# AdaLN transformer block: causal attention with seven-product projections, then top-2 experts

A Trainium2 kernel in Tile, and a series of changes to it. Each change is traced through the code, then its result is given.

The kernel walks sixteen groups `G`, four batch blocks `b` of four head groups `g`, and in each group runs four heads `u`. The Q, K, V and output projections are done with seven block products instead of eight by the generator `seven`, whose products go to PSUM banks of tag "w" (three slots) and whose temporaries are SBUF tiles of pool `att`. `weave` and `by_turns` interleave these generators with scores and attention, and `tc.manual_schedule(engines={ENG.PE})` keeps TensorE in exactly the order of the code; the other engines are ordered by tracked tile dependencies and by slots. After attention each block is normalised again and routed, with token rows placed in the DRAM tile `xs`, which has been zeroed piece by piece before. A last phase runs the shared experts block by block and the chosen experts over tiles of 128 rows, and adds the results to the residual `xres`.

## The inputs

The reference program's inputs, by name, type and shape:

~~~text
L0_attn_x: float32 [4, 512, 512]
L0_attn_Wq: float32 [512, 2048]
L0_attn_bq: float32 [2048]
L0_attn_Wk: float32 [512, 2048]
L0_attn_bk: float32 [2048]
L0_attn_Wv: float32 [512, 2048]
L0_attn_bv: float32 [2048]
L0_attn_Wo: float32 [2048, 512]
L0_attn_bo: float32 [512]
L0_ffn_gate_weight: float32 [8, 512]
L0_ffn_w_gate: float32 [8, 352, 512]
L0_ffn_w_up: float32 [8, 352, 512]
L0_ffn_w_down: float32 [8, 512, 352]
L0_ffn_sw_gate: float32 [704, 512]
L0_ffn_sw_up: float32 [704, 512]
L0_ffn_sw_down: float32 [512, 704]
L0_c: float32 [4, 512]
L0_wmod: float32 [512, 3072]
~~~

## The kernel

This version passes the check below. Parts that the changes do not touch are left out, as marked.

~~~python
from contextlib import ExitStack
import concourse.bass as bass
import concourse.tile as tile
from concourse import mybir
from concourse._compat import with_exitstack
from concourse.masks import make_causal_mask, make_identity
F32 = mybir.dt.float32
AF = mybir.ActivationFunctionType
ALU = mybir.AluOpType
AX = mybir.AxisListType
PSUM = bass.MemoryType.PSUM
P = 128
B, S, D = 4, 512, 512
H, DH = 16, 128
NE, F, NSH = 8, 352, 2
NC = D // P
NTB = S // P
GH = 4
NG = H // GH
HW = S // 2
QT = S // H
FCH = [(0, 128), (128, 128), (256, 96)]
FS = NSH * F
SCH = [(i * P, min(P, FS - i * P)) for i in range(-(-FS // P))]
EW = 2 * NC * F + len(FCH) * D
SW = 2 * NC * FS + len(SCH) * D
EGU = 2 * NC * F
TOPK = 2
CAP = B * S
NT = TOPK * B * S // P + NE - 1
NFILL = 9
NROW = NE * CAP + (NE - 1) * P
I32 = mybir.dt.int32
MASKED = -3.0e38
EPS = 1e-5
SA, CA, GA, SB, CB, GB = range(6)
@with_exitstack
def adaln_block_kernel(
    ctx: ExitStack,
    tc: tile.TileContext,
# ... lines 41 to 47 left out
    bv: bass.AP,
    bo: bass.AP,
    cond: bass.AP,
    wmod: bass.AP,
# ... lines 52 to 55 left out
):
    nc = tc.nc
    qscale = DH**-0.5
    ENG = mybir.EngineType
    const = ctx.enter_context(tc.tile_pool(name="const", bufs=1))
    psum = ctx.enter_context(tc.tile_pool(name="psum", bufs=2, space=PSUM))
    small = ctx.enter_context(tc.tile_pool(name="small", bufs=4))
    work = ctx.enter_context(tc.tile_pool(name="work", bufs=2))
    banks = ExitStack()
    attention = True
    psum2 = banks.enter_context(tc.tile_pool(name="psum2", bufs=1, space=PSUM))
    def bank(tag, name):
        if tag in ("ps", "pt"):
            return psum.tile([P, 512], F32, tag=tag, name=name)
        bufs = {"w": 3, "po": 1}.get(tag) if attention else 2
        return psum2.tile([P, 512], F32, tag=tag, bufs=bufs, name=name)
    ident = const.tile([P, P], F32, name="ident")
    make_identity(nc, ident)
    cmask = const.tile([P, P], F32, name="cmask")
    make_causal_mask(nc, cmask, mask_val=MASKED)
    ones = const.tile([P, P], F32, name="ones")
    nc.gpsimd.memset(ones, 1.0)
    before = const.tile([P, P], F32, name="before")
    nc.gpsimd.affine_select(
        out=before,
        in_=ones,
        compare_op=ALU.is_gt,
        fill=0.0,
        base=0,
        pattern=[[1, P]],
        channel_multiplier=-1,
    )
    rank = const.tile([P, NE], F32, name="rank")
    slot0 = const.tile([P, NE], F32, name="slot0")
    full = const.tile([P, B * NTB], F32, name="full")
    ltri = const.tile([P, NE, NE], F32, name="ltri")
    tileno = const.tile([P, NT], F32, name="tileno")
# ... lines 93 to 101 left out
    nothing = const.tile([P, P], F32, name="nothing")
    nc.gpsimd.memset(nothing, 0.0)
    dram = ctx.enter_context(tc.tile_pool(name="dram", bufs=1, space=bass.MemoryType.DRAM))
    xs = dram.tile([NROW, D], F32, name="xs")
    ys = dram.tile([NT * P, D], F32, name="ys")
    cT = const.tile([P, NC, B], F32, name="cT")
    nc.sync.dma_start(out=cT, in_=cond)
    bqT = const.tile([P, H], F32, name="bqT")
    bkT = const.tile([P, H], F32, name="bkT")
    bvT = const.tile([P, H], F32, name="bvT")
    gwT = const.tile([P, NC, NE], F32, name="gwT")
    mod = const.tile([P, 2, NC, B], F32, name="mod")
    hots = [const.tile([P, B * NTB, NE], F32, name=f"hots_{k}") for k in range(TOPK)]
    cw = [const.tile([P, B * NTB], F32, name=f"cw_{k}") for k in range(TOPK)]
    slots = [const.tile([P, B * NTB], I32, name=f"slots_{k}") for k in range(TOPK)]
    at = const.tile([P, B * NTB, NE], F32, name="at")
    seen = const.tile([P, B * NTB + 1, NE], F32, name="seen")
    nc.gpsimd.memset(seen[:, 0, :], 0.0)
    xr = dram.tile([B - 1, P, NTB * D], F32, name="xr")
    h2 = dram.tile([B, P, NC * S], F32, name="h2")
    xres = {}
    mod_rows = dram.tile([6, B, D], F32, name="mod_rows")
    cs = small.tile([P, NC, B], F32, tag="cs", bufs=1, name="cs")
    nc.scalar.activation(cs, cT, AF.Silu)
    def load_wmod(pool, tag, sec):
        wm = pool.tile([P, NC, D], F32, tag=tag, bufs=2 if tag == "kT" else 1, name=f"wm_{sec}")
        nc.sync.dma_start(
            out=wm,
            in_=wmod[:, sec * D : (sec + 1) * D].rearrange("(c p) n -> p c n", p=P),
        )
        return wm
    def modulate(sec, wm):
        pm = bank("ps", f"pm_{sec}")[:B, :]
        for c in range(NC):
            nc.tensor.matmul(
                pm, lhsT=cs[:, c, :], rhs=wm[:, c, :], start=(c == 0), stop=(c == NC - 1)
            )
        row = work.tile([B, D], F32, tag="gy", name=f"row_{sec}")
        if sec in (CA, CB):
            nc.vector.tensor_scalar_add(row, pm, 1.0)
        elif sec in (SA, SB):
            nc.vector.tensor_copy(row, pm)
        else:
            sgn = work.tile([B, D], F32, tag="gy", name=f"sgn_{sec}")
            nc.vector.tensor_scalar(sgn, pm, 0.0, 2.0, op0=ALU.is_ge, op1=ALU.mult)
            nc.vector.tensor_scalar_mul(row, pm, -1.0)
            nc.vector.tensor_max(row, row, pm)
            nc.vector.tensor_scalar_max(row, row, 0.25)
            nc.vector.tensor_scalar_add(sgn, sgn, -1.0)
            nc.vector.tensor_mul(row, row, sgn)
        if sec in (SA, CA):
            pt = bank("pt", f"pmt_{sec}")
            for c in range(NC):
                nc.tensor.transpose(
                    pt[:, c * B : (c + 1) * B], row[:, c * P : (c + 1) * P], ident[:B, :B]
                )
            nc.vector.tensor_copy(
                mod[:, sec].rearrange("p c b -> p (c b)"), pt[:, : NC * B]
            )
        else:
            nc.sync.dma_start(out=mod_rows[sec], in_=row)
    def spread(dst, sec, b=None):
        if b is None:
            src = mod_rows[sec].unsqueeze(0).to_broadcast([P, B, D])
        else:
            src = mod_rows[sec, b : b + 1, :].to_broadcast([P, D])
        nc.sync.dma_start(out=dst, in_=src)
    right = ExitStack()
    left = ExitStack()
    h2s = {}
    def normed(b, n):
        if n == 1:
            src = xh = late["first"]
        else:
            src = xres[b]
            xh = work.tile([P, NTB, D], F32, tag="xh", bufs=1, name=f"xh_{n}_{b}")
        mv = small.tile([P, NTB, 2], F32, tag="mv", name=f"mv_{n}_{b}")
        for t in range(NTB):
            st = small.tile([P, 6], F32, tag="st", name=f"st_{n}_{b}_{t}")
            nc.vector.bn_stats(st, src[:, t, :])
            nc.vector.bn_aggr(mv[:, t, :], st)
        rstd = small.tile([P, NTB], F32, tag="rstd", name=f"rstd_{n}_{b}")
        nc.vector.tensor_scalar_add(rstd, mv[:, :, 1], EPS)
        nc.vector.reciprocal(rstd, rstd)
        nc.scalar.activation(rstd, rstd, AF.Sqrt)
        for t in range(NTB):
# ... lines 188 to 196 left out
    def turned_block(b, n, xh, c):
        pt = bank("pt", f"pln_{n}_{b}_{c}")
        for t in range(NTB):
            nc.tensor.transpose(
                pt[:, t * P : (t + 1) * P], xh[:, t, c * P : (c + 1) * P], ident
            )
        return pt
    def turn(b, c, xh, dst):
        pt = turned_block(b, 1, xh, c)
        kh, c2 = divmod(c, 2)
        nc.vector.tensor_scalar(
            dst[:, 2 * kh : 2 * kh + 2, c2, :],
            pt.rearrange("p (s w) -> p s w", s=2),
            mod[:, CA, c, b : b + 1],
            mod[:, SA, c, b : b + 1],
            op0=ALU.mult,
            op1=ALU.add,
        )
    def by_rows(b, xh):
        rows = [
            work.tile([P, D], F32, tag=f"rows{k}", bufs=1, name=f"rows{k}_{b}")
            for k in range(2)
        ]
        spread(rows[0], CB, b)
        spread(rows[1], SB, b)
        for t in range(NTB):
            nc.vector.tensor_mul(xh[:, t, :], xh[:, t, :], rows[0])
            nc.gpsimd.tensor_add(xh[:, t, :], xh[:, t, :], rows[1])
    def bc(a):
        return a.unsqueeze(2).to_broadcast([P, NTB, NE])
    def route(b, xh):
        def t8(tag):
            return small.tile([P, NTB, NE], F32, tag=tag, bufs=2, name=f"{tag}_{b}")
        def t1(tag):
            return small.tile([P, NTB], F32, tag=tag, bufs=2, name=f"{tag}_{b}")
        sc, red = t8("sc"), t1("red")
        hTs = {}
        def logits(c):
            pl = bank("w" if attention else "po", f"prt_{b}_{c}")[:, : NTB * NE]
            for t in range(NTB):
                nc.tensor.matmul(
# ... lines 238 to 244 left out
            if c == 0:
                nc.vector.tensor_copy(sc, pl)
            else:
                nc.vector.tensor_add(sc, sc, pl)
        for c in range(NC):
            pt = turned_block(b, 2, xh, c)
            if b + 1 < B:
                hTs[c] = work.tile([P, S], F32, tag="gy", name=f"hT_{b}_{c}")
# ... lines 253 to 268 left out
        def top(k):
            best, first = t1(f"m{k}"), t1(f"f{k}")
            hot = hots[k][:, blks, :]
            nc.vector.tensor_reduce(best, sc, AX.X, ALU.max)
            nc.vector.tensor_tensor(hot, sc, bc(best), ALU.is_equal)
            nc.vector.tensor_tensor(
                hot, hot, rank.unsqueeze(1).to_broadcast([P, NTB, NE]), ALU.mult
            )
            nc.vector.tensor_reduce(first, hot, AX.X, ALU.max)
            nc.vector.tensor_tensor(hot, hot, bc(first), ALU.is_equal)
            return best, hot
# ... lines 280 to 330 left out
    def plan_tiles(shp):
        def t(tag, *dims, dt=F32):
            return shp.tile([P, *dims], dt, tag=tag, name=tag)
        def over(a, n):
            return a.unsqueeze(1).to_broadcast([P, n, a.shape[1]])
        def each(a, n):
            return a.unsqueeze(2).to_broadcast([P, a.shape[1], n])
        pn = bank("pt", "pn")[:, :NE]
        nc.tensor.matmul(pn, lhsT=ones, rhs=seen[:, B * NTB, :], start=True, stop=True)
        count = t("count", NE)
        nc.vector.tensor_copy(count, pn)
        begun = t("begun", NE, B * NTB)
        nc.vector.tensor_tensor(
            begun, each(count, B * NTB), over(full, NE), ALU.is_gt
        )
        tiles = t("tiles", NE)
        nc.vector.tensor_reduce(tiles, begun, AX.X, ALU.add)
        upto = t("upto", NE, NE)
        nc.vector.tensor_tensor(upto, ltri, over(tiles, NE), ALU.mult)
        ends = t("ends", NE)
        nc.vector.tensor_reduce(ends, upto, AX.X, ALU.add)
        past = t("past", NT, NE)
        nc.vector.tensor_tensor(past, each(tileno, NE), over(ends, NT), ALU.is_ge)
        which = t("which", NT)
        nc.vector.tensor_reduce(which, past, AX.X, ALU.add)
        nc.vector.tensor_scalar_min(which, which, float(NE - 1))
        expert_of = t("expert_of", NT, dt=I32)
        nc.vector.tensor_copy(expert_of, which)
        step = t("step", NE)
        nc.vector.tensor_scalar(
            step, tiles, float(-P), float(CAP), op0=ALU.mult, op1=ALU.add
        )
        nc.vector.tensor_tensor(past, past, over(step, NT), ALU.mult)
        nc.vector.tensor_reduce(which, past, AX.X, ALU.add)
        nc.vector.scalar_tensor_tensor(
            which, tileno, float(P), which, op0=ALU.mult, op1=ALU.add
        )
        row_of = t("row_of", NT, dt=I32)
# ... lines 369 to 374 left out
        nc.vector.tensor_add(at, at, over(move, B * NTB))
        rows = []
        for k in range(TOPK):
            mine, row, found = t("mine", B * NTB, NE), t("row", B * NTB), t(f"rows{k}", B * NTB, dt=I32)
            nc.vector.tensor_mul(mine, hots[k], at)
            nc.vector.tensor_reduce(row, mine, AX.X, ALU.add)
            nc.vector.tensor_copy(found, row)
            rows.append(found)
        return expert_of, row_of, rows
    PROD = [(0, 0), (1, 2), (6, 3), (3, 6), (4, 1), (5, 5), (2, 4)]
    def sums_of_a(eng, w):
        eng.tensor_add(w[:, 4], w[:, 2], w[:, 3])
        eng.tensor_sub(w[:, 2], w[:, 0], w[:, 2])
        eng.tensor_sub(w[:, 5], w[:, 4], w[:, 0])
        eng.tensor_sub(w[:, 6], w[:, 1], w[:, 5])
    def sums_of_b(eng, w):
        eng.tensor_sub(w[:, 4], w[:, 3], w[:, 1])
        eng.tensor_sub(w[:, 1], w[:, 1], w[:, 0])
        eng.tensor_sub(w[:, 5], w[:, 3], w[:, 1])
        eng.tensor_sub(w[:, 6], w[:, 5], w[:, 2])
    att = left.enter_context(tc.tile_pool(name="att", bufs=2))
    wts = right.enter_context(tc.tile_pool(name="wts", bufs=2, side="right"))
    def seven(name, n, mm, take):
        def product(k):
            w = bank("w", f"w{k}_{name}")[:, :n]
            mm(k - 1, w)
            return w
        def tmp(k):
            return att.tile(
                [P, n], F32, tag=f"{k}_{n}", bufs=1, name=f"{k}_{name}"
            )
        p1, u2, u3 = (tmp(k) for k in ("p1", "u2", "u3"))
        p5 = tmp("p5") if "p5" in take else None
        take["p1"](p1, product(1))
        yield
        take["u2"](u2, product(6), p1)
        yield
        take["u3"](u3, product(7), u2)
        yield
        w5 = product(5)
        if "p5" in take:
            take["p5"](p5, w5)
        take["22"](p5 if "p5" in take else w5, u3)
        u4 = None
        if "u4" in take:
            u4 = tmp("u4")
            take["u4"](u4, p5 if "p5" in take else w5, u2)
        yield
        take["21"](product(4), u3)
        yield
        take["11"](product(2), p1)
        yield
        take["12"](product(3), *((p5, u2) if u4 is None else (u4,)))
    sbk = const.tile([P, H], F32, name="sbk")
    dbk = const.tile([P, H // 2], F32, name="dbk")
    dbq = const.tile([P, H // 2], F32, name="dbq")
    def load_wq(j):
        w = wts.tile([P, 7, 2, DH], F32, tag="wq", name="wq")
        nc.sync.dma_start(out=w[:, :4].rearrange("p q c n -> p (q c n)"), in_=wq[j])
        sums_of_a(nc.gpsimd, w)
        return w
    def load_wk(i):
        w = wts.tile([P, 7, 2, DH], F32, tag="wk", name="wk")
        nc.sync.dma_start(out=w[:, :4].rearrange("p q c n -> p (q c n)"), in_=wk[i])
        sums_of_a(nc.gpsimd, w)
        return w
    def load_wv(g):
        w = wts.tile([P, 7, 2, 2 * DH], F32, tag="wv", bufs=1, name="wv")
        nc.sync.dma_start(out=w[:, :4].rearrange("p q c n -> p (q c n)"), in_=wv[g])
        sums_of_a(nc.gpsimd, w)
        return w
    def load_wo(b, g):
        w = att.tile([P, 2, 7, HW], F32, tag="wo", bufs=1, name=f"wo_{b}_{g}")
        nc.sync.dma_start(
            out=w[:, :, :4, :].rearrange("p h q n -> p h (q n)"),
            in_=wo[g].rearrange("p (h q) -> p h q", h=2),
        )
        nc.gpsimd.tensor_mul(
            w[:, :, :4, :].rearrange("p h (k s) n -> p h k (s n)", k=2),
            w[:, :, :4, :].rearrange("p h (k s) n -> p h k (s n)", k=2),
            ga_bc[b].unsqueeze(1).unsqueeze(1).to_broadcast([P, 2, 2, D]),
        )
        sums_of_b(nc.gpsimd, w.rearrange("p h q n -> p q h n"))
        return w
    def project_q(b, j, w, qT):
        def mm(i, dst):
            sa, sb_ = PROD[i]
            for c in range(2):
                nc.tensor.matmul(
                    dst,
                    lhsT=w[:, sa, c, :],
                    rhs=h7[b][:, sb_, c, :],
                    start=c == 0,
                    stop=c == 1,
                )
        tokens = qT.rearrange("p (t j) -> p t j", j=H)
        def out(r, s):
            return tokens[:, s * HW : (s + 1) * HW, j + r * (H // 2)]
        bias, d = bqT[:, j : j + 1], dbq[:, j : j + 1]
        yield from seven(
            f"q_{b}_{j}",
            HW,
            mm,
            {
                "p1": lambda o, p: nc.scalar.activation(o, p, AF.Identity, bias=bias),
                "u2": lambda o, p, u: nc.vector.tensor_add(o, p, u),
                "u3": lambda o, p, u: nc.vector.scalar_tensor_tensor(
                    o, p, d, u, op0=ALU.add, op1=ALU.add
                ),
                "22": lambda p, u3: nc.vector.tensor_add(out(1, 1), p, u3),
                "u4": lambda o, p, u2: nc.vector.tensor_add(o, p, u2),
                "21": lambda p, u3: nc.vector.tensor_sub(out(1, 0), u3, p),
                "11": lambda p, p1: nc.vector.tensor_add(out(0, 0), p, p1),
                "12": lambda p, u4: nc.vector.tensor_add(out(0, 1), p, u4),
            },
        )
    def project_k(b, g, ws2, kT):
        def mm(k, dst):
            sa, sb_ = PROD[k]
            for q in range(2):
                for c in range(2):
                    nc.tensor.matmul(
                        dst[:, q * HW : (q + 1) * HW],
                        lhsT=ws2[q][:, sa, c, :],
                        rhs=h7[b][:, sb_, c, :],
                        start=q == 0 and c == 0,
                        stop=q == 1 and c == 1,
                    )
        def out(r, s):
            return kT[:, :, r, s * HW : (s + 1) * HW]
        def by_pair(a):
            return a.rearrange("p (q n) -> p q n", q=2)
        def biased(o, p, biases, scale=1.0):
            for q in range(2):
                nc.scalar.activation(
                    o[:, q], p[:, q], AF.Identity, bias=biases[q], scale=scale
                )
        def add(o, p, u, scale=qscale):
            nc.vector.scalar_tensor_tensor(
                o, by_pair(p), scale, by_pair(u), op0=ALU.mult, op1=ALU.add
            )
        i = g * 2
        bias = [sbk[:, 2 * k : 2 * k + 1] for k in (i, i + 1)]
        d = [dbk[:, k : k + 1] for k in (i, i + 1)]
        def u3(o, p, u):
            ub = att.tile([P, S], F32, tag="u4_512", bufs=1, name=f"ub_{b}_{g}")
            biased(by_pair(ub), by_pair(u), d)
            add(by_pair(o), p, ub)
        yield from seven(
            f"k_{b}_{g}",
            S,
            mm,
            {
                "p1": lambda o, p: biased(by_pair(o), by_pair(p), bias, qscale),
                "u2": lambda o, p, u: add(by_pair(o), p, u),
                "u3": u3,
                "p5": lambda o, p: nc.scalar.mul(o, p, qscale),
                "22": lambda p5, u3: nc.gpsimd.tensor_add(
                    out(1, 1), by_pair(p5), by_pair(u3)
                ),
                "21": lambda p, u3: add(out(1, 0), p, u3, -qscale),
                "u4": lambda o, p5, u2: nc.gpsimd.tensor_add(o, p5, u2),
                "11": lambda p, p1: add(out(0, 0), p, p1),
                "12": lambda p, u4: add(out(0, 1), p, u4),
            },
        )
    def halves(a):
        return a.rearrange("p (t n) -> p t n", t=2)
    def project_v(b, g, w, v):
        def mm(k, dst):
            sa, sb_ = PROD[k]
            for t2 in range(2):
                for c in range(2):
                    nc.tensor.matmul(
                        dst[:, t2 * HW : (t2 + 1) * HW],
                        lhsT=h7[b][:, sb_, c, t2 * P : (t2 + 1) * P],
                        rhs=w[:, sa, c, :],
                        start=t2 == 0 and c == 0,
                        stop=t2 == 1 and c == 1,
                    )
        def out(r, s):
            return v[:, 2 * s : 2 * s + 2, r * HW : (r + 1) * HW]
        yield from seven(
            f"v_{b}_{g}",
            S,
            mm,
            {
                "p1": lambda o, p: nc.scalar.copy(o, p),
                "u2": lambda o, p, u: nc.vector.tensor_add(o, p, u),
                "u3": lambda o, p, u: nc.vector.tensor_add(o, p, u),
                "p5": lambda o, p: nc.scalar.copy(o, p),
                "22": lambda p5, u3: nc.gpsimd.tensor_add(
                    out(1, 1), halves(p5), halves(u3)
                ),
                "21": lambda p, u3: nc.vector.tensor_sub(out(1, 0), halves(u3), halves(p)),
                "u4": lambda o, p5, u2: nc.gpsimd.tensor_add(o, p5, u2),
                "11": lambda p, p1: nc.vector.tensor_add(out(0, 0), halves(p), halves(p1)),
                "12": lambda p, u4: nc.vector.tensor_add(out(0, 1), halves(p), halves(u4)),
            },
        )
    def project_out(b, g, oSs, w):
        def mm(k, dst):
            sa, sb_ = PROD[k]
            for t2 in range(2):
                for hp in range(2):
                    nc.tensor.matmul(
                        dst[:, t2 * HW : (t2 + 1) * HW],
                        lhsT=oSs[hp][:, sa, t2 * P : (t2 + 1) * P],
                        rhs=w[:, hp, sb_, :],
                        start=t2 == 0 and hp == 0,
                        stop=t2 == 1 and hp == 1,
                    )
        def into(r, s):
            return xres[b][:, 2 * r : 2 * r + 2, s * HW : (s + 1) * HW]
        def add(eng, r, s, *terms):
            for t in terms:
                eng.tensor_add(into(r, s), into(r, s), halves(t))
        def last(p, p5, u2):
            add(nc.vector, 0, 1, p)
            add(nc.gpsimd, 0, 1, p5, u2)
        def less(p, u3):
            nc.vector.tensor_sub(into(1, 0), into(1, 0), halves(p))
            add(nc.gpsimd, 1, 0, u3)
        def first(p, p1):
            add(nc.vector, 0, 0, p)
            add(nc.gpsimd, 0, 0, p1)
# ... lines 601 to 615 left out
    QO = [i * (i + 1) // 2 * P for i in range(NTB)]
    KO = [0, 512, 896, 1152]
    def scores(name, u, h, qT, kT, prob):
        rsum = small.tile([P, NTB], F32, tag="rsum", name=f"rsum_{name}")
        for i in range(NTB):
# ... lines 621 to 631 left out
            nmax = small.tile([P, 1], F32, tag="nmax", name=f"nmax_{name}_{i}")
# ... lines 633 to 637 left out
            if i + 1 == NTB:
                nc.vector.reciprocal(rsum, rsum)
                for k in range(NTB):
                    blk = prob[:, QO[k] : QO[k] + (k + 1) * P]
                    nc.scalar.mul(blk, blk, rsum[:, k : k + 1])
            else:
                yield
    def attend(name, u, h, prob, v, oS):
        probT = att.tile([P, 10 * P], F32, tag="probT", bufs=1, name=f"probT_{name}")
        for js in ((0,), (1,), (2, 3)):
# ... lines 648 to 658 left out
            if js[0] != 1:
                nc.vector.tensor_copy(dst, pt[:, :at])
            else:
                nc.scalar.copy(dst, pt[:, :at])
            yield
        po = bank("po", f"po_{name}")
        for j in range(NTB):
# ... lines 666 to 678 left out
        if u % 2 == 1:
            sums_of_a(nc.gpsimd, oS)
    h7, ga_bc, late = {}, {}, {}
    def load_first(b):
        late["first"] = work.tile([P, NTB, D], F32, tag="xh", bufs=1, name=f"xh_1_{b}")
        nc.sync.dma_start(
            out=late["first"], in_=x[b].rearrange("(t p) d -> p t d", p=P)
        )
    def load_x(b):
        xres[b] = work.tile([P, NTB, D], F32, tag="xres", bufs=1, name=f"xres_{b}")
        nc.sync.dma_start(out=xres[b], in_=x[b].rearrange("(t p) d -> p t d", p=P))
    wm = load_wmod(att, "v", SA)
    load_first(0)
    wm2 = load_wmod(att, "kT", CA)
    for dst, src in ((bqT, bq), (bkT, bk), (bvT, bv), (gwT, router)):
        nc.sync.dma_start(out=dst, in_=src)
    wk_t = [load_wk(0), load_wk(1)]
    wq_t = [load_wq(0), load_wq(1)]
    wv_t = [load_wv(0)]
    nc.vector.tensor_scalar_mul(sbk, bkT, qscale)
    nc.vector.tensor_sub(dbk, sbk[:, 1:H:2], sbk[:, 0:H:2])
    nc.vector.tensor_sub(dbq, bqT[:, H // 2 :], bqT[:, : H // 2])
    bo_bc = const.tile([P, D], F32, name="bo_bc")
    def quadrants(b):
        h7[b] = att.tile([P, 7, 2, HW], F32, tag="h7", bufs=1, name=f"h7_{b}")
        for c in range(NC):
            turn(b, c, late["first"], h7[b])
            if c == NC - 1:
                sums_of_b(nc.vector, h7[b])
            else:
                yield
    def with_bias(b):
        ga_bc[b] = att.tile([P, D], F32, tag="ga_bc", bufs=1, name=f"ga_bc_{b}")
        spread(ga_bc[b], GA, b)
        gbo = work.tile([P, D], F32, tag="gy", name=f"gbo_{b}")
        nc.gpsimd.tensor_mul(gbo, bo_bc, ga_bc[b])
        for t in range(NTB):
            nc.gpsimd.tensor_add(xres[b][:, t, :], xres[b][:, t, :], gbo)
    NGB = B * NG
    kTs, vs, oSs, wos, qTs = {}, {}, {}, {}, {}
    def next_k(G):
        b, g = divmod(G, NG)
        kTs[G] = att.tile([P, 2, 2, S], F32, tag="kT", name=f"kT_{b}_{g}")
        yield from project_k(b, g, [wk_t.pop(0), wk_t.pop(0)], kTs[G])
        if G + 1 < NGB:
            wk_t.extend(load_wk(2 * ((g + 1) % NG) + q) for q in range(2))
    def next_q(b, j):
        if j == 0:
            qTs[b] = att.tile([P, H * S], F32, tag="qT", bufs=1, name=f"qT_{b}")
        yield from project_q(b, j, wq_t.pop(0), qTs[b])
        if j + 2 < H // 2 or b + 1 < B:
            wq_t.append(load_wq((j + 2) % (H // 2)))
    def queries(b):
        return in_order(*(next_q(b, j) for j in range(H // 2)))
    def next_v(G):
        b, g = divmod(G, NG)
        vs[G] = att.tile([P, NTB, GH * DH], F32, tag="v", bufs=1, name=f"v_{G}")
        yield from project_v(b, g, wv_t.pop(0), vs[G])
        if G + 1 < NGB:
            wv_t.append(load_wv((g + 1) % NG))
    def next_o(G):
        yield from project_out(*divmod(G, NG), oSs.pop(G), wos.pop(G))
        if (G + 1) % NG:
            wos[G + 1] = load_wo(*divmod(G + 1, NG))
    def first_half(G, u, prob):
        b, g = divmod(G, NG)
        yield from scores(f"{G}_{u}", u, g * GH + u, qTs[b], kTs[G], prob)
    def second_half(G, u, prob):
        if u % 2 == 0:
            oSs.setdefault(G, []).append(
                att.tile([P, 7, HW], F32, tag="oS", name=f"oS_{G}_{u}")
            )
        h = G % NG * GH + u
        yield from attend(f"{G}_{u}", u, h, prob, lambda: vs[G], oSs[G][-1])
    def second_norm(b):
        xh = normed(b, 2)
        by_rows(b, xh)
        if b < B - 1:
            nc.sync.dma_start(out=xr[b], in_=xres[b].rearrange("p t d -> p (t d)"))
        yield
        yield from route(b, xh)
    def by_turns(*gens):
        gens = list(gens)
        while gens:
            for gen in list(gens):
                if next(gen, gens) is gens:
                    gens.remove(gen)
                yield
    def in_order(*gens):
        for gen in gens:
            while next(gen, gens) is not gens:
                yield
            yield
    def weave(main, n, fill, count):
        done = 0
        for k in range(n):
            next(main, None)
            while done * n < count * (k + 1):
                done += 1
                next(fill, None)
    def drain(gen):
        for _ in gen:
            pass
    SEVEN = 7
    with tc.manual_schedule(engines={ENG.PE}):
        modulate(SA, wm)
        modulate(CA, wm2)
        normed(0, 1)
        drain(quadrants(0))
        load_x(0)
        nc.sync.dma_start(out=bo_bc, in_=bo.to_broadcast([P, D]))
        drain(next_k(0))
        weave(queries(0), 8 * SEVEN, next_v(0), SEVEN)
        mods = [GA, SB, CB, GB]
        wm = load_wmod(work, "xh", mods[0])
        pending = None
        fill = iter(())
        for G in range(NGB):
            b, g = divmod(G, NG)
            for u in range(GH):
                prob = att.tile([P, 10 * P], F32, tag="prob", name=f"prob_{G}_{u}")
                parts = [first_half(G, u, prob)]
                if pending is not None:
                    parts.append(second_half(*pending))
                pending = (G, u, prob)
                count = 0
                if u == 0:
                    fill = next_k(G + 1) if g == 0 else iter(())
                    count = 2
                elif u == 1 and g > 0:
                    fill = in_order(next_v(G), next_o(G - 1))
                    count = 2 * SEVEN
                elif u == 2 and g == 3 and b + 1 < B:
                    fill = in_order(quadrants(b + 1), next_k(G + 1))
                    count = NC
                elif u == 2 and 0 < g < 3:
                    fill = next_k(G + 1)
                    count = 3
                else:
                    count = 4 if g < 3 else SEVEN
                if g == 0 and b > 0 and u < 3:
                    if u == 0:
                        late["second"] = second_norm(b - 1)
                        next(late["second"])
                    elif u == 1:
                        fill = by_turns(fill, late["second"])
                        count = 5
                    else:
                        count = 9
                main = by_turns(*parts)
                weave(main, 4 * len(parts), fill, count)
                if u == 3 or (u == 1 and g > 0):
                    drain(fill)
                    fill = iter(())
                if g == 3 and u == 3 and b + 1 < B:
                    long = in_order(second_half(*pending), next_o(G), next_v(G + 1))
                    weave(queries(b + 1), 8 * SEVEN, long, 4 + 2 * SEVEN)
                    pending = None
                if mods:
                    modulate(mods[0], wm)
                    if mods.pop(0) == GA:
                        with_bias(0)
                        wos[0] = load_wo(0, 0)
                    if mods:
                        wm = load_wmod(work, "xh", mods[0])
                if b + 1 < B:
                    if (g, u) == (1, 2):
                        load_first(b + 1)
                    elif (g, u) == (2, 1):
                        normed(b + 1, 1)
                if b > 0 and (g, u) == (0, 3):
                    load_x(b)
                    with_bias(b)
                    wos[G] = load_wo(b, 0)
                if 1 <= G <= NFILL // GH + 1 and GH * (G - 1) + u < NFILL:
                    k, n = GH * (G - 1) + u, NROW // P // NFILL
                    nc.sync.dma_start(
                        out=xs[k * n * P : (k + 1) * n * P, :].rearrange(
                            "(p n) (c w) -> p (n c) w", p=P, w=P
                        ),
                        in_=nothing.unsqueeze(1).to_broadcast([P, n * NC, P]),
                    )
            if G == NGB - 1:
                right.close()
        shp = right.enter_context(tc.tile_pool(name="shared", bufs=1, side="right"))
        ws = shp.tile([P, 2 * NC * FS], F32, name="ws")
        nc.sync.dma_start(out=ws, in_=wshr[:, : 2 * NC * FS])
        drain(second_half(*pending))
        drain(next_o(NGB - 1))
    left.close()
    banks.close()
    moe = left.enter_context(tc.tile_pool(name="moe", bufs=2, reuse_waits="tile"))
    attention = False
    psum2 = banks.enter_context(tc.tile_pool(name="psum3", bufs=2, space=PSUM))
    gb_bc = moe.tile([P, B, D], F32, tag="gb_bc", bufs=1, name="gb_bc")
    sgu = ws.rearrange("p (w c f) -> p w c f", w=2, c=NC)
    sdn = moe.tile([P, len(SCH), D], F32, tag="sdn", bufs=1, name="sdn")
    def shared_hidden(b, k):
# ... lines 877 to 888 left out
        sg = moe.tile([P, S], F32, tag="sg", name=f"sg_{b}_{k}")
        nc.scalar.activation(sg[:fn, :], pg[:fn, :], AF.Silu)
        hid = moe.tile([P, S], F32, tag="hid", bufs=len(SCH) + 1, name=f"hid_{b}_{k}")
        nc.vector.tensor_mul(hid[:fn, :], sg[:fn, :], pu[:fn, :])
        return hid
    def shared_down(b, hids):
        for t in range(NTB):
# ... lines 896 to 905 left out
            sy = work.tile([P, D], F32, tag="gy", name=f"sy_{bt}")
# ... lines 907 to 910 left out
    wgu = [moe.tile([P, EGU], F32, tag=f"wgu{j}", bufs=1, name=f"wgu{j}") for j in range(2)]
    wdn = [moe.tile([P, EW - EGU], F32, tag=f"wdn{j}", bufs=1, name=f"wdn{j}") for j in range(2)]
    expert = {}
    def other(i):
        if i < 2:
            return {}
        return dict(
            cond=expert[i] != expert[i - 2]
        )
    def load_in(i):
        expert[i] = e = nc.sync.value_load(
            expert_of[0:1, i : i + 1], min_val=0, max_val=NE - 1
        )
        nc.sync.dma_start(
            out=wgu[i % 2],
            in_=wexp[bass.ds(e, 1), :, :EGU].rearrange("o p w -> p (o w)"),
            **other(i),
        )
    def load_rows(i):
        r = nc.sync.value_load(row_of[0:1, i : i + 1], min_val=0, max_val=NROW - P)
        xt = moe.tile([P, D], F32, tag="xt", bufs=3, name=f"xt_{i}")
        nc.sync.dma_start(out=xt, in_=xs[bass.ds(r, P), :])
        return xt
    def load_down(i):
        e = expert[i]
        nc.sync.dma_start(
            out=wdn[i % 2],
            in_=wexp[bass.ds(e, 1), :, EGU:].rearrange("o p w -> p (o w)"),
            **other(i),
        )
    def tile_in(i, xt):
        pt = bank("pt", f"pxt_{i}")
        for c in range(NC):
            nc.tensor.transpose(
                pt[:, c * P : (c + 1) * P], xt[:, c * P : (c + 1) * P], ident
            )
        xT = moe.tile([P, NC, P], F32, tag="xT", name=f"xT_{i}")
        nc.vector.tensor_copy(xT.rearrange("p c s -> p (c s)"), pt)
        return xT
    def tile_hidden(i, xT):
# ... lines 951 to 962 left out
        sg = moe.tile([P, F], F32, tag="tsg", name=f"tsg_{i}")
        nc.scalar.activation(sg, pg[:, :F], AF.Silu)
        ht = moe.tile([P, F], F32, tag="ht", name=f"ht_{i}")
        nc.vector.tensor_mul(ht, sg, pu[:, :F])
        return ht
    def tile_turn(i, ht):
        pt = bank("pt", f"pht_{i}")
        for k, (f0, fn) in enumerate(FCH):
            nc.tensor.transpose(pt[:fn, k * P : (k + 1) * P], ht[:, f0 : f0 + fn], ident)
        hT_t = moe.tile([P, len(FCH), P], F32, tag="hTt", name=f"hTt_{i}")
        nc.vector.tensor_copy(
            hT_t[:, 0:2, :].rearrange("p k s -> p (k s)"), pt[:, : 2 * P]
        )
        nc.scalar.copy(hT_t[:96, 2, :], pt[:96, 2 * P : 3 * P])
        return hT_t
    def tile_down(i, hT_t):
# ... lines 979 to 987 left out
        yt = moe.tile([P, D], F32, tag="yt", name=f"yt_{i}")
        nc.scalar.copy(yt, py)
        return yt
    def keep(i, yt):
        nc.sync.dma_start(out=ys[i * P : (i + 1) * P, :], in_=yt)
    half = B // 2
    def finish(bt):
        b, t = divmod(bt, NTB)
        nc.sync.dma_start(out=out[b, t * P : (t + 1) * P, :], in_=xres[b][:, t, :])
    y_sb = []
    def fetch(n, bt):
        if not y_sb:
            y_sb.append(work.tile([P, 2, TOPK, D], F32, tag="xh", bufs=1, name="y_sb"))
        y = y_sb[0][:, n % 2]
        for k in range(TOPK):
            nc.gpsimd.indirect_dma_start(
                out=y[:, k, :],
                out_offset=None,
                in_=ys,
                in_offset=bass.IndirectOffsetOnAxis(ap=rows[k][:, bt : bt + 1], axis=0),
            )
    def combine(n, bt):
        b, t = divmod(bt, NTB)
        y1, y2 = (y_sb[0][:, n % 2, k, :] for k in range(TOPK))
        nc.vector.tensor_scalar_mul(y1, y1, cw[0][:, bt : bt + 1])
        nc.vector.scalar_tensor_tensor(
            y2, y2, cw[1][:, bt : bt + 1], y1, op0=ALU.mult, op1=ALU.add
        )
        nc.vector.tensor_mul(y2, y2, gb_bc[:, b, :])
        nc.gpsimd.tensor_add(xres[b][:, t, :], xres[b][:, t, :], y2)
        if b < half:
            finish(bt)
    with tc.manual_schedule(engines={ENG.PE, ENG.DVE, ENG.Activation, ENG.SP}):
        def load_h2(b):
            h2s[b] = moe.tile([P, NC, S], F32, tag="h2", bufs=2, name=f"h2s_{b}")
            nc.sync.dma_start(out=h2s[b].rearrange("p c s -> p (c s)"), in_=h2[b])
# ... lines 1024 to 1029 left out
        for b in range(B - 1):
            xres[b] = moe.tile([P, NTB, D], F32, tag=f"xr{b}", bufs=1, name=f"xr_{b}")
# ... lines 1032 to 1035 left out
        def shared(b, k):
            hids[b].append(shared_hidden(b, k))
            if k == 0 and b % half > 0:
                shared_down(b - 1, hids.pop(b - 1))
        for n, step in enumerate(first):
# ... lines 1041 to 1044 left out
            elif n == 2:
                h2s[B - 1] = moe.tile([P, NC, S], F32, tag="h2b", bufs=1, name="h2s_last")
# ... lines 1047 to 1094 left out
def kernel(**inputs):
# ... lines 1096 to 1099 left out
    def per_head(v):
        return v.reshape(H, DH).T
    def by_chunk(w):
        e, k, n = w.shape
        c = -(-k // P)
        full = np.zeros((e, c * P, n), w.dtype)
        full[:, :k] = w
        return full.reshape(e, c, P, n).transpose(0, 2, 1, 3).reshape(e, P, c * n)
    def chunked(w):
        return w.T.reshape(NC, P, w.shape[0]).transpose(1, 0, 2)
    def by_quadrant(w, r):
        n = w.shape[-1]
        w = w.reshape(2, 2, P, 2, r, n)
        return w.transpose(4, 2, 3, 0, 1, 5).reshape(r, P, 8 * n)
# ... lines 1114 to 1154 left out
    for name, v in given.items():
        v = np.ascontiguousarray(v)
        arrays[f"in_{name}_dram"] = v
        args.append(
            nc.dram_tensor(
# ... lines 1160 to 1162 left out
    args.append(nc.dram_tensor("out_0_dram", (B, S, D), F32, kind="ExternalOutput").ap())
# ... lines 1164 to 1168 left out
~~~

## The check

Each version is built for the chip and then run in the instruction-level simulator with its race detector on. The run must end, and the outputs must be finite and agree with the reference within bounds. A version can fail by a data race (a PSUM bank conflict among them), a semaphore race, a deadlock, NaN or inf, wrong values, a read of memory that it has not written, or a refusal by the build. The simulator fills memory that was never written with NaN and refuses most reads of bytes that still belong to an earlier tile. Tile gives a tile its slot at its first write; tiles of one tag take their slots in the order in which the code first writes them, while other ready work may be reordered; a deadlock over slots is found when the kernel is built.

## Change 1, to the kernel above

~~~diff
--- before.py
+++ after.py
@@ -803,7 +803,7 @@
                 pending = (G, u, prob)
                 count = 0
                 if u == 0:
-                    fill = next_k(G + 1) if g == 0 else iter(())
+                    fill = keys = next_k(G + 1) if g < 3 else iter(())
                     count = 2
                 elif u == 1 and g > 0:
                     fill = in_order(next_v(G), next_o(G - 1))
@@ -812,10 +812,10 @@
                     fill = in_order(quadrants(b + 1), next_k(G + 1))
                     count = NC
                 elif u == 2 and 0 < g < 3:
-                    fill = next_k(G + 1)
-                    count = 3
+                    fill = keys
+                    count = 2
                 else:
-                    count = 4 if g < 3 else SEVEN
+                    count = 3 if g < 3 else SEVEN
                 if g == 0 and b > 0 and u < 3:
                     if u == 0:
                         late["second"] = second_norm(b - 1)
~~~

The change creates `next_k(G + 1)` at `u == 0` for every `g < 3`, keeps it in `keys`, resumes it at `u == 2`, and lowers two step counts. Two things are to be checked: whether `keys` has run to its end before `first_half` reads `kTs[G + 1]`, and whether `next_v` and `next_o` can get the `p1_512` and `u2_512` slots while `keys` is suspended.

For g of 1 and 2, `keys` gets 2 steps at `u == 0`, 2 at `u == 2` and 3 at `u == 3`, where `drain(fill)` follows. Those are the seven steps of `seven`, and for g of 0 the generator stays in `fill` until the same drain. `kTs[G + 1]` is complete before its `first_half` is issued.

The two steps at `u == 0` write p1 and u2. The p1 tile still awaits `take["11"]`, the sixth step, and u2 awaits `take["u3"]` and `take["u4"]`, so the only slots of `p1_512` and `u2_512` stay held. At `u == 1`, `next_v(G)` is run to its end. Its `product(1)` fills one "w" bank, and `nc.scalar.copy(o, p)` waits for `p1_512`. `product(6)` and `product(7)` fill the other two; u2 needs p1 and u3 needs u2, so no bank is emptied.

`product(5)` then waits for a bank. PE keeps code order, so `product(2)` of `keys`, whose `take["11"]` would release p1, stands behind it. The circle is closed.

Verdict: it deadlocks.

Result: the version deadlocked.

~~~text
DeadlockException: Deadlock detected!
Tile wo_0_1_1337 (needed by I-1338, InstDMACopy from kernel.py::448) is waiting for a slot of tag 'wo' of pool 'att' (bufs=1); all of that tag's slots are held by wo_0_0_838.
Tile wv_1251 (needed by I-1252, InstDMACopy from kernel.py::443) is waiting for a slot of tag 'wv' (without tag= or offset=, a tile's tag is its name) of pool 'wts' (bufs=1); all of that tag's slots are held by wv_720.
Tile wk_1480 (needed by I-1481, InstDMACopy from kernel.py::438) is waiting for a slot of tag 'wk' (without tag= or offset=, a tile's tag is its name) of pool 'wts' (bufs=2); all of that tag's slots are held by wk_969, wk_975.
[cut]
~~~

## Change 2, to the kernel above

~~~diff
--- before.py
+++ after.py
@@ -504,7 +504,7 @@
             return kT[:, :, r, s * HW : (s + 1) * HW]
         def by_pair(a):
             return a.rearrange("p (q n) -> p q n", q=2)
-        def biased(o, p, biases, scale=1.0):
+        def biased(o, p, biases, scale):
             for q in range(2):
                 nc.scalar.activation(
                     o[:, q], p[:, q], AF.Identity, bias=biases[q], scale=scale
@@ -517,9 +517,8 @@
         bias = [sbk[:, 2 * k : 2 * k + 1] for k in (i, i + 1)]
         d = [dbk[:, k : k + 1] for k in (i, i + 1)]
         def u3(o, p, u):
-            ub = att.tile([P, S], F32, tag="u4_512", bufs=1, name=f"ub_{b}_{g}")
-            biased(by_pair(ub), by_pair(u), d)
-            add(by_pair(o), p, ub)
+            biased(by_pair(o), by_pair(p), d, qscale)
+            nc.gpsimd.tensor_add(o, o, u)
         yield from seven(
             f"k_{b}_{g}",
             S,
@@ -687,8 +686,8 @@
     def load_x(b):
         xres[b] = work.tile([P, NTB, D], F32, tag="xres", bufs=1, name=f"xres_{b}")
         nc.sync.dma_start(out=xres[b], in_=x[b].rearrange("(t p) d -> p t d", p=P))
+    load_first(0)
     wm = load_wmod(att, "v", SA)
-    load_first(0)
     wm2 = load_wmod(att, "kT", CA)
     for dst, src in ((bqT, bq), (bkT, bk), (bvT, bv), (gwT, router)):
         nc.sync.dma_start(out=dst, in_=src)
~~~

The change makes `u3` in `project_k` scale and bias the product straight into `o`, adds `u` there on GpSimd without `ub`, and issues `load_first(0)` before `load_wmod(att, "v", SA)`. Two things are to be checked: whether `u3` still holds the scaled product plus `dbk` plus `u2`, every GpSimd operand lying in SBUF, and whether the `xh` and `v` tiles keep a workable order of first writes.

`biased` writes `scale` times `p[:, q]` plus `biases[q]`, so `o` first holds qscale times `product(7)` plus `d`. `nc.gpsimd.tensor_add(o, o, u)` then adds u2, which gives the same three terms as the route through `ub`. Only ScalarE reads the bank; `o` and `u` are tiles of the SBUF pool `att`, as the Trainium skill's page "PSUM — Partial Sum Buffer" demands of a GpSimd operand. The tracked accesses to `o` make the add wait for both activations, and make `"22"` and `"21"` wait for the add. The default of `scale` is gone, but the `"p1"` call passes `qscale`.

`load_first(0)` writes tag "xh" of `work`, and `load_wmod(att, "v", SA)` writes tag "v" of `att`, so neither can hold the other's slot. Within "xh" the order stays `xh_1_0`, then the `wm` of `mods[0]`; within "v" it stays `wm`, then `vs[0]`. Only the issue order on the sync queue moves, and `modulate` and `normed` each depend on their own load.

Verdict: it passes the check.

Result: the version passed the check.

## Change 3, to the kernel above

~~~diff
--- before.py
+++ after.py
@@ -401,10 +401,9 @@
             return w
         def tmp(k):
             return att.tile(
-                [P, n], F32, tag=f"{k}_{n}", bufs=1, name=f"{k}_{name}"
-            )
-        p1, u2, u3 = (tmp(k) for k in ("p1", "u2", "u3"))
-        p5 = tmp("p5") if "p5" in take else None
+                [P, S], F32, tag=k, bufs=2 if k == "u4" else 1, name=f"{k}_{name}"
+            )[:, :n]
+        p1, u2, u3, p5 = (tmp(k) for k in ("p1", "u2", "u3", "p5"))
         take["p1"](p1, product(1))
         yield
         take["u2"](u2, product(6), p1)
@@ -803,7 +802,7 @@
                 pending = (G, u, prob)
                 count = 0
                 if u == 0:
-                    fill = next_k(G + 1) if g == 0 else iter(())
+                    fill = keys = next_k(G + 1) if g < 3 else iter(())
                     count = 2
                 elif u == 1 and g > 0:
                     fill = in_order(next_v(G), next_o(G - 1))
@@ -812,10 +811,10 @@
                     fill = in_order(quadrants(b + 1), next_k(G + 1))
                     count = NC
                 elif u == 2 and 0 < g < 3:
-                    fill = next_k(G + 1)
-                    count = 3
+                    fill = keys
+                    count = 2
                 else:
-                    count = 4 if g < 3 else SEVEN
+                    count = 3 if g < 3 else SEVEN
                 if g == 0 and b > 0 and u < 3:
                     if u == 0:
                         late["second"] = second_norm(b - 1)
~~~

The change gives the temporaries of `seven` one set of tags for both widths, with two `u4` slots, and starts `next_k(G + 1)` as `keys` at `u == 0`, resuming it at `u == 2`. Two things are to be checked: whether `queries` woven with `next_v` or `next_o` can share single `p1`, `u2` and `u3` slots, and whether `next_v` can get `p1` and `u2` while `keys` is suspended.

`weave(queries(0), 8 * SEVEN, next_v(0), SEVEN)` issues step 1 of `next_v(0)` after k = 0. Step 2 needs 56 < 7(k + 1), so it follows k = 8, which is step 2 of query j = 1. With the width gone from the tag, both share one "p1" slot. Query j = 0 releases it at `take["11"]`; the p1 of `next_v(0)` then holds it until its own `take["11"]`, step 6, after k = 40.

At k = 7, `product(1)` of j = 1 fills a "w" bank, and its activation waits for "p1". At k = 8, `product(6)` fills a second, and its u2 needs that p1. `product(6)` of `next_v(0)` fills the third; its u2 comes after that of j = 1 in the single "u2" slot. At k = 9, `product(7)` of j = 1 finds three banks held. PE keeps code order, so `product(2)` of `next_v(0)` is stuck behind it.

The suspended `keys` holding "p1" and "u2" against `next_v(G)` is a second fault, but it first arises at G = 1.

Verdict: it deadlocks.

Result: the version deadlocked.

~~~text
DeadlockException: Deadlock detected!
Tile wv_727 (needed by I-728, InstDMACopy from kernel.py::442) is waiting for a slot of tag 'wv' (without tag= or offset=, a tile's tag is its name) of pool 'wts' (bufs=1); all of that tag's slots are held by wv_239.
Tile wm_3_853 (needed by I-854, InstDMACopy from kernel.py::128) is waiting for a slot of tag 'xh' of pool 'work' (bufs=1); all of that tag's slots are held by wm_2_773.
Tile p1_q_0_1_448 (needed by I-455, InstActivation from kernel.py::478) is waiting for a slot of tag 'p1' of pool 'att' (bufs=1); all of that tag's slots are held by p1_v_0_0_406.
Tile w7_q_0_1_466 (needed by I-467, InstMatmult from kernel.py::462) is waiting for a slot of tag 'w' of pool 'psum2' (bufs=3); all of that tag's slots are held by w1_q_0_1_452, w6_q_0_1_456, w6_v_0_0_460.
[cut]
~~~

## Change 4, to the kernel above

~~~diff
--- before.py
+++ after.py
@@ -28,7 +28,7 @@
 TOPK = 2
 CAP = B * S
 NT = TOPK * B * S // P + NE - 1
-NFILL = 9
+NFILL = 15
 NROW = NE * CAP + (NE - 1) * P
 I32 = mybir.dt.int32
 MASKED = -3.0e38
@@ -175,6 +175,12 @@
         else:
             src = xres[b]
             xh = work.tile([P, NTB, D], F32, tag="xh", bufs=1, name=f"xh_{n}_{b}")
+            rows = [
+                work.tile([P, D], F32, tag=f"rows{k}", bufs=1, name=f"rows{k}_{b}")
+                for k in range(2)
+            ]
+            spread(rows[0], CB, b)
+            spread(rows[1], SB, b)
         mv = small.tile([P, NTB, 2], F32, tag="mv", name=f"mv_{n}_{b}")
         for t in range(NTB):
             st = small.tile([P, 6], F32, tag="st", name=f"st_{n}_{b}_{t}")
~~~

The change zeroes `xs` in fifteen pieces instead of nine, and has `normed` also allocate and load `rows0` and `rows1` before the second norm. Two things are to be checked: whether the fifteen pieces cover `xs` and none issued at `G == 4` erases rows that `route` has already written, and whether the `rows` tiles of `normed` release their single slots to those of `by_rows`.

`NROW` is 8 * 2048 + 7 * 128 = 17280, or 135 blocks of 128 rows, and fifteen pieces of n = 9 blocks cover it exactly. Pieces 0 to 11 go out at G 1 to 3. Pieces 12, 13 and 14 follow u 0, 1 and 2 of G 4 and begin at rows 13824, 14976 and 16128. At u 0, `second_norm(0)` has only reached the `yield` in front of `route`, so piece 12 precedes every write of `route` in the code, and the tracked accesses to `xs` keep that order. By `plan_tiles`, tile j of expert e starts at 2048e + 128j. Block 0 gives an expert at most 512 rows, placed before later blocks are known, so expert 7 uses only 14336 to 14847 and the other experts lie below. Pieces 13 and 14 begin above that.

The `rows` tiles in `normed` are written by `spread` and read by nothing, so each slot is held only until its DMA completes. `by_rows` takes new tiles on the same tags and loads them again; `tensor_mul` and `tensor_add` read these. The tags already had one slot each, so no space is added.

Verdict: it passes the check.

Result: the version passed the check.
